# A change to a kernel

A Trainium2 kernel in Tile for eight cores. Each change is traced through the code before it is run; then its result is given, and at the end why.

## The inputs

From the reference program:

~~~python
kernel_name = 'mk_adj_resnorm_d4_adj_r2_f6f165'
~~~

The reference program's inputs, by name, type and shape, before any split over the cores:

~~~text
x: bfloat16 [4096, 128]
adj: bfloat16 [4096, 4096]
L0_gnn_W1: bfloat16 [128, 128]
L0_gnn_f1: bfloat16 [4096]
L0_gnn_W2: bfloat16 [128, 128]
L0_gnn_f2: bfloat16 [4096]
L1_gnn_beta: bfloat16 [1]
L2_gnn_W_msg: bfloat16 [128, 128]
L2_gnn_b_msg: bfloat16 [128]
L2_gnn_W_ih: bfloat16 [384, 128]
L2_gnn_W_hh: bfloat16 [384, 128]
L2_gnn_b_ih: bfloat16 [384]
L2_gnn_b_hh: bfloat16 [384]
L3_gnn_W_self: bfloat16 [128, 128]
L3_gnn_W_neigh: bfloat16 [128, 128]
~~~

## The kernel

This version passes the check below.

~~~python
import concourse.bass as bass
from concourse import mybir
F32 = mybir.dt.float32
BF16 = mybir.dt.bfloat16
ALU = mybir.AluOpType
ACT = mybir.ActivationFunctionType
ENG = mybir.EngineType
ROWS = ("core_a", "core_b", "hbm")
GROUP = [list(range(8))]
EPS = 1e-5
EPS_N = 1e-7 * EPS / (128.0 + 1e-7)
CHUNKS = ((0, 1), (1, 1), (2, 2))
OUTS = ((0, 2), (2, 1), (3, 1))
def input_shard_spec():
    return {
        "adj": (ROWS, None),
        "L0_gnn_f1": (ROWS,),
        "L0_gnn_f2": (ROWS,),
    }
def kernel(tc, ins, outs):
    nc = tc.nc
    x, adj, out = ins["x"], ins["adj"], outs[0]
    V, S, T, G = nc.vector, nc.scalar, nc.tensor, nc.gpsimd
    with (
        tc.sbuf_pool(name="const", bufs=1) as const,
        tc.sbuf_pool(name="work", bufs=2) as work,
        tc.psum_pool(name="accp", bufs=1) as accp,
    ):
        ones = const.tile([128, 128], BF16, name="ones")
        V.memset(ones[:], 1.0)
        ident = const.tile([128, 128], BF16, name="ident")
        G.affine_select(out=ident[:], in_=ones[:], compare_op=ALU.is_equal, fill=0.0, base=0,
                        pattern=[[-1, 128]], channel_multiplier=1)
        epsc = const.tile([128, 1], F32, name="epsc")
        V.memset(epsc[:], EPS)
        mhalf = const.tile([128, 4], F32, name="mhalf")
        V.memset(mhalf[:], -0.5)
        adjn = const.tile([128, 8, 4, 512], BF16, name="adjn")
        xall = const.tile([128, 8, 4, 128], BF16, name="xall")
        adjv = adj[:, :].rearrange("(p t) (r c) -> p r t c", t=4, c=512)
        xv = x[:, :].rearrange("(r p t) d -> p r t d", p=128, t=4)
        w = {}
        def load_w(eng, *ks):
            for k in ks:
                w[k] = const.tile([128, 128], BF16, name=k)
                eng.dma_start(out=w[k][:], in_=ins[k][:, :])
        f1 = const.tile([128, 4], BF16, name="f1")
        def load_adj(r, a=0, b=4):
            nc.sync.dma_start(out=adjn[:, r, a:b, :], in_=adjv[:, r, a:b, :])
        def load_x(r):
            nc.sync.dma_start(out=xall[:, r, :, :], in_=xv[:, r, :, :])
        load_adj(0, 0, 2)
        load_adj(0, 2, 4)
        load_x(0)
        for r in range(1, 8):
            if r == 6:
                nc.sync.dma_start(out=f1[:], in_=ins["L0_gnn_f1"][:].rearrange("(p t) -> p t", t=4))
                load_w(nc.sync, "L0_gnn_W1")
            if r == 7:
                load_x(7)
                load_adj(7, 0, 2)
                load_adj(7, 2, 4)
            else:
                load_adj(r)
                load_x(r)
        load_w(nc.sync, "L0_gnn_W2")
        f2 = const.tile([128, 4], BF16, name="f2")
        nc.sync.dma_start(out=f2[:], in_=ins["L0_gnn_f2"][:].rearrange("(p t) -> p t", t=4))
        beta = const.tile([128, 1], BF16, name="beta")
        nc.sync.dma_start(out=beta[:], in_=ins["L1_gnn_beta"][:].unsqueeze(0).to_broadcast([128, 1]))
        for k in ("L2_gnn_W_ih", "L2_gnn_W_hh"):
            w[k] = const.tile([128, 3, 128], BF16, name=k)
            nc.sync.dma_start(out=w[k][:], in_=ins[k][:, :].rearrange("(g p) d -> p g d", p=128))
        load_w(nc.sync, "L2_gnn_W_msg", "L3_gnn_W_self", "L3_gnn_W_neigh")
        pid = nc.sync.partition_id()
        xloc = const.tile([128, 4, 128], BF16, name="xloc")
        nc.sync.dma_start(out=xloc[:], in_=x[bass.ds(pid * 512, 512), :].rearrange("(p t) d -> p t d", t=4))
        bmsg = const.tile([128, 1], BF16, name="bmsg")
        nc.sync.dma_start(out=bmsg[:], in_=ins["L2_gnn_b_msg"][:].rearrange("(p o) -> p o", o=1))
        bih = const.tile([128, 3], BF16, name="bih")
        nc.sync.dma_start(out=bih[:], in_=ins["L2_gnn_b_ih"][:].rearrange("(g p) -> p g", p=128))
        bhh = const.tile([128, 3], BF16, name="bhh")
        nc.sync.dma_start(out=bhh[:], in_=ins["L2_gnn_b_hh"][:].rearrange("(g p) -> p g", p=128))
        AT = const.tile([128, 8, 4, 512], BF16, name="AT")
        ET = const.tile([128, 8, 4, 512], BF16, name="ET")
        sets = []
        for k in range(3):
            sets.append([const.tile([128, 8, n * 130], BF16, name="g%d_%d" % (k, c)) for c, (_, n) in enumerate(CHUNKS)])
        names = {"s1": 0, "xw2": 1, "s2": 0, "xn": 1, "x1": 2, "x2": 0, "x3": 1, "fin": 2}
        wid = {n: (130 if n in ("x1", "xw2") else 128) for n in names}
        chs = {n: (OUTS if n == "fin" else CHUNKS) for n in names}
        gfull = {n: [sets[s][c] for c in range(3)] for n, s in names.items()}
        gat = {n: [gfull[n][c][:, :, 0:chs[n][c][1] * wid[n]] for c in range(3)] for n in names if n != "fin"}
        mine = {n: [const.tile([128, chs[n][c][1], wid[n]], BF16, name="m_%s%d" % (n, c)) for c in range(3)] for n in names}
        mine["x2"] = [mine["x2"][c][:] for c in range(2)] + [mine["x2"][2][:, k:k + 1, :] for k in range(2)]
        gat["x2"] = gat["x2"][:2] + [gfull["x2"][2][:, :, k * 128:(k + 1) * 128] for k in range(2)]
        gfull["fin"] = [sets[2][2], sets[0][2], sets[0][2]]
        gat["fin"] = [sets[2][2][:, :, 0:256], sets[0][2][:, :, 0:128], sets[0][2][:, :, 128:256]]
        for c in range(3):
            V.memset(mine["x1"][c][:, :, 128:130], 1.0)
            V.memset(mine["xw2"][c][:, :, 128:130], 1.0)
        cc_cm = tc.collective(replica_groups=GROUP, shared_outs=[g[:] for s in sets for g in s], sems=4 * len(names))
        cc = cc_cm.__enter__()
        order = list(names)
        def gather(n, c):
            sem = cc.sems[order.index(n) * 4 + c]
            inc = cc.remote_dma_broadcast_einops(gat[n][c], mine[n][c][:, :, :].rearrange("p t d -> p (t d)"),
                                                 remote_sem=sem, repeat="R p f -> S p R f")
            cc.wait_inc(sem, inc, acquire=[gat[n][c]])
        def xj(n, c, r, tt):
            wd = wid[n]
            return gfull[n][c][:, r, tt * wd:(tt + 1) * wd]
        plan = []
        def at(t, fn, *a):
            plan.append((t, len(plan), fn, a))
        def chain(t, steps):
            for d, fn in steps:
                at(t, fn)
                t += d + 0.2
            return t
        def run():
            for t, _, fn, a in sorted(plan, key=lambda e: e[:2]):
                fn(*a)
        pools = {}
        def open_pool(key, **kw):
            cm = tc.psum_pool(name=key, **kw)
            pools[key] = (cm, cm.__enter__())
        def close_pool(key):
            pools.pop(key)[0].__exit__(None, None, None)
        def bank(shape, dt, name):
            return pools["pp"][1].tile(shape, dt, name=name, tag="pp")
        ms = tc.manual_schedule(engines={ENG.PE, ENG.DVE, ENG.Activation, ENG.Pool})
        ms.__enter__()
        open_pool("pp", bufs=4)
        wtmp = const.tile([128, 4], BF16, name="wtmp")
        S.activation(wtmp[:], ones[:, 0:4], ACT.Exp)
        pwarm = bank([128, 512], F32, "pwarm")
        for k in range(23):
            T.matmul(pwarm[:, 0:128], ones[:], ones[:], start=True, stop=True)
        acc1 = [accp.tile([128, n * 128], F32, name="a%d" % c, tag="a%d" % c) for c, (_, n) in enumerate(CHUNKS)]
        amx = const.tile([128, 4, 512], BF16, name="amx")
        def load_tr(r, h):
            if r == 7 and h == 1:
                for g in range(2):
                    pt = bank([128, 2, 256], BF16, "pt")
                    for t in range(2):
                        for q in range(2):
                            T.transpose(pt[:, q, t * 128:(t + 1) * 128], adjn[:, r, 2 * h + t, 2 * g + q:512:4], ident[:])
                    (V.tensor_copy if g else S.copy)(AT[:, r, 2 * g:2 * g + 2, 256:512], pt[:])
                return
            pt = bank([128, 4, 256], BF16, "pt")
            for t in range(2):
                for q in range(4):
                    T.transpose(pt[:, q, t * 128:(t + 1) * 128], adjn[:, r, 2 * h + t, q:512:4], ident[:])
            o = AT[:, r, :, h * 256:(h + 1) * 256]
            if h == 0:
                V.tensor_copy(o, pt[:])
            else:
                S.copy(o, pt[:])
        def load_max(r):
            if r == 1:
                V.tensor_tensor(amx[:], adjn[:, 0, :, :], adjn[:, 1, :, :], ALU.max)
            elif r > 1:
                V.tensor_tensor(amx[:], amx[:], adjn[:, r, :, :], ALU.max)
        def load_mm(r, gs):
            for g in gs:
                t0, nt = CHUNKS[g]
                for t in range(4):
                    T.matmul(acc1[g][:], xall[:, r, t, :], AT[:, r, t, t0 * 128:(t0 + nt) * 128],
                             start=(r == 0 and t == 0), stop=(r == 7 and t == 3))
        load_tr(0, 0)
        load_tr(0, 1)
        for r in range(1, 7):
            load_tr(r, 0)
            load_tr(r, 1)
            load_max(r)
            load_mm(r - 1, (0, 1, 2))
        load_tr(7, 0)
        load_max(7)
        load_mm(6, (0, 1))
        T1 = 20.0
        MM = 0.066
        def proj_chain(n, wt, c, accs, relu, scale):
            t0, nt = CHUNKS[c]
            h = {}
            def a():
                h["y"] = work.tile([128, nt * 128], BF16, name="yT%d" % c)
                if relu:
                    V.tensor_scalar(h["y"][:], accs[c][:], 0.0, None, ALU.max)
                elif c < 2:
                    S.copy(h["y"][:], accs[c][:])
                else:
                    V.tensor_copy(h["y"][:], accs[c][:])
            def b():
                h["p"] = bank([128, nt, 128], F32, "ps")
                for k in range(nt):
                    T.matmul(h["p"][:, k, :], h["y"][:, k * 128:(k + 1) * 128], wt[:], start=True, stop=True)
            def d():
                if scale is None:
                    V.tensor_copy(mine[n][c][:, :, 0:128], h["p"][:])
                else:
                    V.tensor_tensor(mine[n][c][:, :, 0:128], h["p"][:],
                                    scale[:, t0:t0 + nt].unsqueeze(2).to_broadcast([128, nt, 128]), ALU.mult)
                gather(n, c)
            return [(0.26, a), (0.1, b), (0.26, d)]
        at(T1, load_mm, 7, (0,))
        at(T1 + 0.26, load_mm, 7, (1,))
        at(T1 + 0.52, load_mm, 6, (2,))
        at(T1 + 1.04, load_tr, 7, 1)
        at(T1 + 2.1, load_mm, 7, (2,))
        for c, off in enumerate((0.45, 0.75, 2.8)):
            chain(T1 + off, proj_chain("s1", w["L0_gnn_W1"], c, acc1, False, f1))
        def stage(n, natural, T0, posts, width=128, seeded=None, gaps=(0, 0), planned=False):
            accs = []
            gs = [(t * 128, 128) for t in range(4)] if natural else [(t0 * 128, k * 128) for t0, k in CHUNKS]
            def mm(g, c, r, tt, st, sp):
                if not accs:
                    accs.extend(accp.tile([128, width if natural else wd_], F32, name="a%d" % q, tag="a%d" % q)
                                for q, (_, wd_) in enumerate(gs))
                if seeded and st:
                    seeded(g, accs)
                a = AT[:, r, CHUNKS[c][0] + tt, gs[g][0]:gs[g][0] + gs[g][1]]
                st = st and not seeded
                if natural:
                    T.matmul(accs[g][:], a, gfull[n][c][:, r, tt * wid[n]:tt * wid[n] + width], start=st, stop=sp)
                else:
                    T.matmul(accs[g][:], xj(n, c, r, tt), a, start=st, stop=sp)
            t = T0
            done = []
            for c in range(3):
                if c:
                    t += gaps[c - 1]
                for g in range(len(gs)):
                    nj = 8 * CHUNKS[c][1]
                    for k in range(nj):
                        at(t, mm, g, c, k % 8, k // 8, c == 0 and k == 0, c == 2 and k == nj - 1)
                        t += gs[g][1] / 128 * MM
                    if c == 2:
                        done.append(t)
            for k, td in enumerate(done):
                (put if planned else chain)(td + (0.0 if planned else 0.2), posts(k, accs))
            return t
        def warm(t0, t1, every, pool, tag):
            h = {}
            def go():
                if not h:
                    h["t"] = pool().tile([128, 128], F32, name="wm", tag=tag)
                T.matmul(h["t"][:], ones[:], ones[:], start=True, stop=True)
            t = t0
            while t < t1:
                at(t, go)
                t += every
        am = const.tile([128, 4], BF16, name="am")
        amrow = const.tile([128, 512], BF16, name="amrow")
        bwrow = const.tile([128, 512], BF16, name="bwrow")
        bw = const.tile([128, 4], BF16, name="bw")
        hold = {}
        def spread(key, src, dst):
            def a():
                d = work.tile([128, 4, 128], BF16, name="dg")
                V.tensor_tensor(d[:], ident[:].unsqueeze(1).to_broadcast([128, 4, 128]),
                                src[:].unsqueeze(2).to_broadcast([128, 4, 128]), ALU.mult)
                hold[key] = d
            def b():
                hold[key, 1] = bank([128, 512], F32, "pr")
                T.matmul(hold[key, 1][:], ones[:], hold[key][:].rearrange("p t d -> p (t d)"), start=True, stop=True)
            def c():
                V.tensor_copy(dst[:], hold[key, 1][:])
            return [(0.4, a), (0.5, b), (0.4, c)]
        def rm1():
            V.tensor_tensor(amx[:, :, 0:256], amx[:, :, 0:256], amx[:, :, 256:512], ALU.max)
            V.tensor_tensor(amx[:, :, 0:128], amx[:, :, 0:128], amx[:, :, 128:256], ALU.max)
            V.tensor_reduce(am[:], amx[:, :, 0:128], mybir.AxisListType.X, ALU.max)
        f2f = const.tile([128, 4], F32, name="f2f")
        def bw1():
            V.tensor_copy(f2f[:], f2[:])
            c2 = work.tile([128, 4], F32, name="c2")
            V.tensor_scalar(c2[:], am[:], 1.0, 1e9, ALU.subtract, ALU.mult)
            V.tensor_tensor(c2[:], c2[:], c2[:], ALU.mult)
            b2 = work.tile([128, 3], F32, name="b2")
            V.tensor_copy(b2[:, 0:1], beta[:])
            V.tensor_scalar(b2[:, 1:2], beta[:], b2[:, 0:1], float(2.0 ** 50), ALU.mult, ALU.mult)
            V.tensor_scalar(b2[:, 2:3], beta[:], 1.0 / (128.0 + 1e-7), None, ALU.mult)
            V.tensor_scalar(bw[:], c2[:], b2[:, 1:2], b2[:, 2:3], ALU.is_lt, ALU.mult)
        difs = {}
        def f_dif(r, h, eng):
            d = work.tile([128, 2, 512], BF16, name="dif", bufs=4)
            eng.tensor_tensor(d[:], AT[:, r, 2 * h:2 * h + 2, :], amrow[:].unsqueeze(1).to_broadcast([128, 2, 512]), ALU.subtract)
            difs[r, h] = d
        def f_exp(r, h):
            S.activation(ET[:, r, 2 * h:2 * h + 2, :], difs[r, h][:], ACT.Exp, scale=1e9)
        todo = [(r, h) for h in range(2) for r in range(8)]
        def exps(t, k, eng=V):
            for q in range(k):
                if todo:
                    rh = todo.pop(0)
                    at(t, f_dif, *rh, eng)
                    t += 0.65 if eng is V else 1.9
                    at(t + 0.15, f_exp, *rh)
        wT = const.tile([128, 7, 128], BF16, name="wT")
        brz = const.tile([128, 2], F32, name="brz")
        bmsgf = const.tile([128, 1], F32, name="bmsgf")
        bin_ = const.tile([128, 1], F32, name="bin_")
        bhn = const.tile([128, 1], F32, name="bhn")
        cen = const.tile([128, 128], BF16, name="cen")
        wsi = const.tile([128, 2, 128], BF16, name="wsi")
        w3h = const.tile([128, 384], BF16, name="w3h")
        def gc1():
            pw = bank([128, 8, 128], BF16, "pw")
            T.transpose(pw[:, 0, :], w["L2_gnn_W_msg"][:], ident[:])
            for g in range(3):
                T.transpose(pw[:, 1 + g, :], w["L2_gnn_W_ih"][:, g, :], ident[:])
                T.transpose(pw[:, 4 + g, :], w["L2_gnn_W_hh"][:, g, :], ident[:])
            hold["pw"] = pw
        def gc1v():
            V.tensor_copy(wT[:], hold["pw"][:, 0:7, :])
            V.tensor_scalar(cen[:], ident[:], 1.0 / 128.0, None, ALU.subtract)
            V.tensor_copy(wsi[:, 0, :], w["L3_gnn_W_neigh"][:])
            V.tensor_tensor(wsi[:, 1, :], w["L3_gnn_W_self"][:], ident[:], ALU.add)
        def gc2():
            pc = bank([128, 3, 128], F32, "pc")
            T.matmul(pc[:, 0, :], cen[:], ident[:], start=True, stop=True)
            T.matmul(pc[:, 1, :], cen[:], wsi[:, 0, :], start=True, stop=True)
            T.matmul(pc[:, 2, :], cen[:], wsi[:, 1, :], start=True, stop=True)
            V.tensor_scalar(w3h[:], pc[:].rearrange("p a b -> p (a b)"), 0.5, None, ALU.mult)
            V.tensor_tensor(brz[:], bih[:, 0:2], bhh[:, 0:2], ALU.add)
            V.tensor_scalar(brz[:], brz[:], 0.5, None, ALU.mult)
            V.tensor_copy(bmsgf[:], bmsg[:])
            V.tensor_copy(bin_[:], bih[:, 2:3])
            V.tensor_scalar(bhn[:], bhh[:, 2:3], 0.5, None, ALU.mult)
        rdeg = const.tile([128, 4], F32, name="rdeg")
        T2 = T1 + 3.5
        at(T1 + 3.2, gc1)
        at(T1 + 3.8, rm1)
        chain(T1 + 5.5, spread("am", am, amrow))
        exps(T2 + 4.1, 2)
        T3 = stage("s1", False, T2, lambda c, accs: proj_chain("xw2", w["L0_gnn_W2"], c, accs, True, None))
        exps(T2 + 7.6, 1)
        def post3(t, accs):
            c = min(t, 2)
            def a():
                V.tensor_scalar(mine["s2"][c][:, t - CHUNKS[c][0], :], accs[t][:, 0:128], f2f[:, t:t + 1], None, ALU.mult)
                if t != 2:
                    gather("s2", c)
            def b():
                V.tensor_scalar(rdeg[:, t:t + 1], accs[t][:, 128:129], 1.0, None, ALU.max)
            return [(0.3, a), (0.1, b)]
        at(T3 + 1.2, bw1)
        exps(T3 + 1.6, 2, G)
        exps(T3 + 2.1, 2)
        at(T3 + 3.4, gc1v)
        at(T3 + 4.2, gc2)
        T4 = stage("xw2", True, T3, post3, width=129)
        for q in range(3):
            exps(T4 - 2.8 + 1.06 * q, 1)
        chain(T4 + 0.5, spread("bw", bw, bwrow))
        exps(T4 + 1.0, 2, G)
        at(T4 + 1.0, lambda: V.reciprocal(rdeg[:], rdeg[:]))
        exps(T4 + 2.0, 5)
        qT = const.tile([128, 512], BF16, name="qT")
        def bn(z, key):
            hold[key, "st"] = work.tile([128, 6], F32, name="st", bufs=6)
            V.bn_stats(hold[key, "st"][:], z)
        def aggr(key):
            hold[key] = work.tile([128, 2], F32, name="mv", bufs=8)
            V.bn_aggr(hold[key][:], hold[key, "st"][:])
        def add_eps(o, key, eps):
            V.tensor_scalar(o, hold[key][:, 1:2], float(eps), None, ALU.add)
        def pow_(key, k):
            hold[key, "rs"] = work.tile([128, k], F32, name="rs%d" % k, bufs=6)
            G.tensor_tensor(hold[key, "rs"][:], hold[key, "ve"][:], mhalf[:, 0:k], ALU.pow)
        def ve(key, k):
            hold[key, "ve"] = work.tile([128, k], F32, name="ve%d" % k, bufs=6)
        def norm(o, z, key, r):
            V.tensor_scalar(o, z, hold[key][:, 0:1], r, ALU.subtract, ALU.mult)
        def put(t, steps):
            for o, fn in steps:
                at(t + o, fn)
        def post4(t, accs):
            c = min(t, 2)
            k = t - CHUNKS[c][0]
            key = ("4", t)
            pair = ("4p", t // 2)
            sl = slice(t * 128, (t + 1) * 128)
            h = {}
            def b():
                aggr(key)
                ve(key, 1)
                add_eps(hold[key, "ve"][:], key, EPS_N)
                if t % 2 == 0:
                    ve(pair, 2)
                add_eps(hold[pair, "ve"][:, t % 2:t % 2 + 1], key, EPS)
            def d():
                h["xn"] = work.tile([128, 128], BF16, name="xn")
                norm(h["xn"][:], accs[t][:], key, hold[key, "rs"][:])
            def e():
                if t < 2:
                    h["pt"] = bank([128, 128], BF16, "ptq")
                else:
                    h["pt"] = accp.tile([128, 128], BF16, name="ptq%d" % t, tag="a%d" % (t - 2))
                T.transpose(h["pt"][:], h["xn"][:], ident[:])
            def f():
                S.copy(mine["xn"][c][:, k, :], h["pt"][:])
                if t != 2:
                    gather("xn", c)
            def g():
                V.tensor_tensor(qT[:, sl], h["pt"][:], bwrow[:, sl], ALU.mult)
            def i():
                norm(mine["x1"][c][:, k, 0:128], accs[t][:], key, hold[pair, "rs"][:, t % 2:t % 2 + 1])
                if t != 2:
                    gather("x1", c)
            R = accs
            steps = [(0.2, lambda: bn(accs[t][:], key)), (0.53, b), (0.95, lambda: pow_(key, 1)), (1.65, d), (2.12, e),
                     (2.4, f), (2.45, g)]
            if t % 2:
                steps.append((1.75, lambda: pow_(pair, 2)))
            steps.append((3.6 - 1.06 * (t % 2) + 0.3 * (t % 2), i))
            return steps
        T5 = stage("s2", True, T4, post4, planned=True,
                   seeded=lambda g, accs: T.matmul(accs[g][:], ident[:], xloc[:, g, :], start=True, stop=False))
        att_cm = tc.sbuf_pool(name="att", bufs=3)
        def open_att():
            close_pool("pp")
            open_pool("sps", bufs=2, reuse_waits="tile")
            pools["att"] = (att_cm, att_cm.__enter__())
        oacc = []
        def open_o():
            oacc.extend(accp.tile([128, 129], F32, name="o%d" % t, tag="a%d" % t) for t in range(4))
        units = []
        for half in range(2):
            for c in range(2):
                for r in (0, 4):
                    units.append((half * 256, 2, [(c, r + q, 0) for q in range(4)]))
            if half == 0:
                for r in (0, 2, 4, 6):
                    units.append((0, 2, [(2, r + q // 2, q % 2) for q in range(4)]))
        for t in (2, 3):
            for r in (0, 4):
                units.append((t * 128, 1, [(2, r + q // 2, q % 2) for q in range(8)]))
        nu = len(units)
        Ps = {}
        def scores(k):
            i0, nt, bl = units[k]
            sp = pools["sps"][1].tile([128, len(bl), nt * 128], F32, name="sp", tag="sp")
            for q, (c, r, tt) in enumerate(bl):
                T.matmul(sp[:, q, :], xj("xn", c, r, tt), qT[:, i0:i0 + nt * 128], start=True, stop=True)
            e = pools["att"][1].tile([128, len(bl), nt * 128], BF16, name="e")
            S.activation(e[:], sp[:], ACT.Exp)
            Ps[k] = e
        def mask(k):
            i0, nt, bl = units[k]
            e = Ps[k]
            P = pools["att"][1].tile([128, len(bl), nt * 128], BF16, name="P")
            c, r, _ = bl[0]
            if c < 2:
                V.tensor_tensor(P[:], e[:], ET[:, r:r + 4, c, i0:i0 + nt * 128], ALU.mult)
            else:
                V.tensor_tensor(P[:].rearrange("p (a b) i -> p a b i", b=2), e[:].rearrange("p (a b) i -> p a b i", b=2),
                                ET[:, r:r + len(bl) // 2, 2:4, i0:i0 + nt * 128], ALU.mult)
            Ps[k] = P
        first = [True] * 4
        def pv_mm(k):
            i0, nt, bl = units[k]
            for t in range(i0 // 128, i0 // 128 + nt):
                lastu = max(q for q in range(nu) if units[q][0] <= t * 128 < units[q][0] + units[q][1] * 128)
                o = t * 128 - i0
                for q, (c, r, tt) in enumerate(bl):
                    T.matmul(oacc[t][:], Ps[k][:, q, o:o + 128], gfull["x1"][c][:, r, tt * 130:tt * 130 + 129],
                             start=first[t], stop=(k == lastu and q == len(bl) - 1))
                    first[t] = False
        TA = T5 + 1.2
        UN = 1.06
        tk = lambda k: TA + UN * k
        at(TA - 0.1, open_att)
        at(tk(2) + 0.35, open_o)
        for k in range(nu):
            at(tk(k), scores, k)
            at(tk(k) + 1.75, mask, k)
            at(tk(k) + 2.52, pv_mm, k)
        T6 = tk(nu - 1) + 3.05
        def post5(T0, ts):
            n = len(ts)
            key = ("5", ts[0])
            zs = {}
            def a(t):
                zs[t] = work.tile([128, 128], F32, name="z", bufs=4)
                zs[t, 1] = work.tile([128, 1], F32, name="rz", bufs=4)
                V.reciprocal(zs[t, 1][:], oacc[t][:, 128:129])
            def b(t):
                c = min(t, 2)
                V.scalar_tensor_tensor(zs[t][:], oacc[t][:, 0:128], zs[t, 1][:], mine["x1"][c][:, t - CHUNKS[c][0], 0:128], ALU.mult, ALU.add)
            def d(k):
                if k == 0:
                    ve(key, n)
                add_eps(hold[key, "ve"][:, k:k + 1], ("5", ts[k], 1), EPS)
            def e(k):
                t = ts[k]
                norm(mine["x2"][t][:, 0, :], zs[t][:], ("5", t, 1), hold[key, "rs"][:, k:k + 1])
                gather("x2", t)
            for k, t in enumerate(ts):
                at(T0 + 0.08 * k, a, t)
                at(T0 + 0.25 + 0.3 * k, b, t)
                at(T0 + 0.65 + 0.3 * k, lambda t: bn(zs[t][:], ("5", t, 1)), t)
                at(T0 + 1.0 + 0.3 * k, lambda t: aggr(("5", t, 1)), t)
                at(T0 + 1.2 + 0.3 * k, d, k)
                at(T0 + 2.3 + 0.3 * k, e, k)
            at(T0 + 1.45 + 0.3 * (n - 1), pow_, key, n)
        post5(tk(7) + 3.2, (0, 1))
        post5(tk(13) + 3.2, (2,))
        post5(tk(15) + 3.2, (3,))
        def close_att():
            close_pool("sps")
            open_pool("pp", bufs=4, reuse_waits="tile")
        at(T6, close_att)
        x2T = const.tile([128, 512], BF16, name="x2T")
        hn = const.tile([128, 512], BF16, name="hn")
        def prep6(c):
            t0, nt = CHUNKS[c]
            sl = slice(t0 * 128, (t0 + nt) * 128)
            h = {}
            def a():
                h["pt"] = bank([128, nt * 128], BF16, "pt")
                for k in range(nt):
                    T.transpose(h["pt"][:, k * 128:(k + 1) * 128], mine["x2"][t0 + k][:, 0, :], ident[:])
            def b():
                V.tensor_copy(x2T[:, sl], h["pt"][:])
            def d():
                h["ph"] = bank([128, nt * 128], F32, "ph")
                T.matmul(h["ph"][:], wT[:, 6, :], x2T[:, sl], start=True, stop=True)
            def e():
                S.activation(hn[:, sl], h["ph"][:], ACT.Identity, scale=0.5, bias=bhn[:])
            return [(0.2, a), (0.3, b), (0.2, d), (0.3, e)]
        chain(T6 + 2.2, prep6(0))
        chain(T6 + 2.5, prep6(1))
        chain(T6 + 4.2, prep6(2))
        s3 = const.tile([128, 4, 128], F32, name="s3")
        def post6(c, accs):
            t0, nt = CHUNKS[c]
            n = nt * 128
            sl = slice(t0 * 128, t0 * 128 + n)
            h = {}
            def wt(key, dt):
                h[key] = work.tile([128, n], dt, name="%s%d" % (key, nt))
                return h[key]
            def s0():
                V.tensor_copy(wt("aT", BF16)[:], accs[c][:])
            def s1():
                h["pm"] = bank([128, 2, n], F32, "pm")
                T.matmul(h["pm"][:, 0, :], wT[:, 0, :], h["aT"][:], start=True, stop=True)
                h["rz"] = bank([128, 2, n], F32, "rzp")
                T.matmul(h["rz"][:, 0, :], wT[:, 4, :], x2T[:, sl], start=True, stop=False)
            def s2():
                S.activation(wt("msg", BF16)[:], h["pm"][:, 0, :], ACT.Relu, bias=bmsgf[:])
            def s3_():
                T.matmul(h["rz"][:, 0, :], wT[:, 1, :], h["msg"][:], start=False, stop=True)
                T.matmul(h["rz"][:, 1, :], wT[:, 5, :], x2T[:, sl], start=True, stop=False)
                T.matmul(h["rz"][:, 1, :], wT[:, 2, :], h["msg"][:], start=False, stop=True)
                T.matmul(h["pm"][:, 1, :], wT[:, 3, :], h["msg"][:], start=True, stop=True)
            def s4():
                S.activation(wt("tr", BF16)[:], h["rz"][:, 0, :], ACT.Tanh, bias=brz[:, 0:1], scale=0.5)
            def s4b():
                S.activation(wt("tz", BF16)[:], h["rz"][:, 1, :], ACT.Tanh, bias=brz[:, 1:2], scale=0.5)
            def s5():
                V.scalar_tensor_tensor(wt("u", F32)[:], h["tr"][:], 1.0, hn[:, sl], ALU.add, ALU.mult)
            def s6():
                V.tensor_tensor(h["u"][:], h["u"][:], h["pm"][:, 1, :], ALU.add)
            def s6b():
                V.tensor_scalar(wt("oz", BF16)[:], h["tz"][:], -1.0, 1.0, ALU.mult, ALU.add)
                V.scalar_tensor_tensor(wt("gT", BF16)[:], h["tz"][:], 3.0, x2T[:, sl], ALU.add, ALU.mult)
            def s7():
                S.activation(wt("nT", BF16)[:], h["u"][:], ACT.Tanh, bias=bin_[:])
            def s8():
                V.tensor_tensor(wt("eT", BF16)[:], h["oz"][:], h["nT"][:], ALU.mult)
            def s9():
                h["z3"] = []
                for k in range(nt):
                    z3 = bank([128, 384], F32, "z3")
                    T.matmul(z3[:], h["gT"][:, k * 128:(k + 1) * 128], w3h[:], start=True, stop=False)
                    T.matmul(z3[:], h["eT"][:, k * 128:(k + 1) * 128], w3h[:], start=False, stop=True)
                    h["z3"].append(z3)
            def s10(k):
                bn(h["z3"][k][:, 0:128], ("6", c, k))
            def s10b(k):
                aggr(("6", c, k))
            def s10c(k):
                if k == 0:
                    ve(("6", c), nt)
                add_eps(hold[("6", c), "ve"][:, k:k + 1], ("6", c, k), EPS)
            def s12(k):
                r = hold[("6", c), "rs"][:, k:k + 1]
                V.tensor_scalar(mine["x3"][c][:, k, :], h["z3"][k][:, 128:256], r, None, ALU.mult)
                if k == nt - 1:
                    gather("x3", c)
            def s13(k):
                S.activation(s3[:, t0 + k, :], h["z3"][k][:, 256:384], ACT.Copy, scale=hold[("6", c), "rs"][:, k:k + 1])
            if nt == 1:
                o = (0.2, 0.6, 0.93, 1.38, 1.8, 2.3, 2.25, 2.62, 2.87, 3.0, 3.5, 3.8, 4.2, 4.53, 4.73, 4.95, 5.7, 6.2)
            else:
                o = (0.2, 0.75, 1.1, 1.65, 2.15, 2.55, 2.75, 3.25, 3.6, 3.75, 4.4, 4.85, 5.35, 5.7, 5.9, 6.35, 7.2, 7.9)
            fns = (s0, s1, s2, s3_, s4, s4b, s5, s6, s6b, s7, s8, s9)
            steps = list(zip(o, fns))
            for q, fn in enumerate((s10, s10b, s10c)):
                for k in range(nt):
                    steps.append((o[12 + q] + 0.25 * k, lambda fn=fn, k=k: fn(k)))
            steps.append((o[15], lambda: pow_(("6", c), nt)))
            for k in range(nt):
                steps.append((o[16] + 0.25 * k, lambda k=k: s12(k)))
                steps.append((o[17] + 0.25 * k, lambda k=k: s13(k)))
            return steps
        T7 = stage("x2", False, T6, post6, gaps=(0, 0.3), planned=True)
        outv = out[:, :].rearrange("(r p t) d -> p r t d", p=128, t=4)
        def post7(t, accs):
            c = max(t - 1, 0)
            key = ("7", t)
            h = {}
            def a():
                h["z"] = work.tile([128, 128], F32, name="z", bufs=4)
                V.scalar_tensor_tensor(h["z"][:], accs[t][:], rdeg[:, t:t + 1], s3[:, t, :], ALU.mult, ALU.add)
            def d():
                h["sd"] = work.tile([128, 1], F32, name="sd", bufs=4)
                S.activation(h["sd"][:], hold[key][:, 1:2], ACT.Sqrt, bias=epsc[:])
            def e():
                V.reciprocal(h["sd"][:], h["sd"][:])
            def f():
                norm(mine["fin"][c][:, t - OUTS[c][0], :], h["z"][:], key, h["sd"][:])
                if t:
                    gather("fin", c)
                if t % 2:
                    nc.sync.dma_start(out=outv[:, :, t - 1:t + 1, :],
                                      in_=gfull["fin"][c][:, :, 0:256].rearrange("p r (t d) -> p r t d", d=128))
            return [(0.2, a), (0.6, lambda: bn(h["z"][:], key)), (0.95, lambda: aggr(key)), (1.2, d), (1.6, e), (1.8, f)]
        at(T7 + 9.0, lambda: S.activation(wtmp[:], ones[:, 0:4], ACT.Sqrt))
        warm(T7 + 0.1, T7 + 4.4, 0.13, lambda: accp, "a3")
        stage("x3", True, T7 + 4.5, post7, gaps=(0, 0.5), planned=True)
        run()
        ms.__exit__(None, None, None)
        pools["att"][0].__exit__(None, None, None)
        cc_cm.__exit__(None, None, None)
        close_pool("pp")
~~~

## The check

Each version is built for the chip and then run in the instruction-level simulator with its race detector on. The run must end, and the outputs must be finite and agree with the reference within bounds. A version can fail by a data race, a semaphore race, a deadlock, NaN or inf, wrong values, a read of memory that it has not written, or a refusal by the build. The simulator fills memory that was never written with NaN and refuses most reads of bytes that still belong to an earlier tile. Tile gives a tile its slot at its first write; tiles of one tag take their slots in the order in which the code first writes them, while other ready work may be reordered; a deadlock over slots is found when the kernel is built. The race detector takes semaphore waits and drains, with what follows from them, as order. Queue order serves between TensorE's matmuls and transposes, except in the row-tile case below; on another engine it does not order a compute instruction's write after an earlier compute instruction's read, whatever the distance. It also counts as data races, when nothing orders them, two engines on one PSUM bank and 32-partition quadrant, reads included; two matmuls from different row tiles of one tiling mode into one bank and quadrant; and two Pool instructions in which different Q7 cores both read or both write the same 16 partitions, the cores being counted from each operand's start partition. A wait on an engine's compute instruction covers its earlier compute instructions. Most reads of SBUF or PSUM bytes last written under another tensor's name are refused, padding included.

## Change 1, to the kernel above

~~~diff
--- before.py
+++ after.py
@@ -333,6 +333,7 @@
         at(T1 + 3.2, gc1)
         at(T1 + 3.8, rm1)
         chain(T1 + 5.5, spread("am", am, amrow))
+        exps(T2 + 3.9, 1, G)
         exps(T2 + 4.1, 2)
         T3 = stage("s1", False, T2, lambda c, accs: proj_chain("xw2", w["L0_gnn_W2"], c, accs, True, None))
         exps(T2 + 7.6, 1)
@@ -354,7 +355,7 @@
         for q in range(3):
             exps(T4 - 2.8 + 1.06 * q, 1)
         chain(T4 + 0.5, spread("bw", bw, bwrow))
-        exps(T4 + 1.0, 2, G)
+        exps(T4 + 0.9, 1, G)
         at(T4 + 1.0, lambda: V.reciprocal(rdeg[:], rdeg[:]))
         exps(T4 + 2.0, 5)
         qT = const.tile([128, 512], BF16, name="qT")
@@ -400,7 +401,7 @@
                     h["pt"] = accp.tile([128, 128], BF16, name="ptq%d" % t, tag="a%d" % (t - 2))
                 T.transpose(h["pt"][:], h["xn"][:], ident[:])
             def f():
-                S.copy(mine["xn"][c][:, k, :], h["pt"][:])
+                (S.copy if t < 2 else V.tensor_copy)(mine["xn"][c][:, k, :], h["pt"][:])
                 if t != 2:
                     gather("xn", c)
             def g():
@@ -409,13 +410,12 @@
                 norm(mine["x1"][c][:, k, 0:128], accs[t][:], key, hold[pair, "rs"][:, t % 2:t % 2 + 1])
                 if t != 2:
                     gather("x1", c)
-            R = accs
-            steps = [(0.2, lambda: bn(accs[t][:], key)), (0.53, b), (0.95, lambda: pow_(key, 1)), (1.65, d), (2.12, e),
-                     (2.4, f), (2.45, g)]
+            o = 1.06 * (t - 3)
+            steps = [(o + 0.2, lambda: bn(accs[t][:], key)), (o + 0.53, b), (o + 0.95, lambda: pow_(key, 1)), (o + 1.65, d),
+                     (o + 2.12, e), (o + 2.4, f), (o + 2.45, g), ((1.4, 1.9, 3.9, 4.2)[t], i)]
             if t % 2:
-                steps.append((1.75, lambda: pow_(pair, 2)))
-            steps.append((3.6 - 1.06 * (t % 2) + 0.3 * (t % 2), i))
-            return steps
+                steps.append(((0.55, 2.95)[t // 2], lambda: pow_(pair, 2)))
+            return [(a - o, fn) for a, fn in steps]
         T5 = stage("s2", True, T4, post4, planned=True,
                    seeded=lambda g, accs: T.matmul(accs[g][:], ident[:], xloc[:, g, :], start=True, stop=False))
         att_cm = tc.sbuf_pool(name="att", bufs=3)
@@ -468,7 +468,7 @@
                     T.matmul(oacc[t][:], Ps[k][:, q, o:o + 128], gfull["x1"][c][:, r, tt * 130:tt * 130 + 129],
                              start=first[t], stop=(k == lastu and q == len(bl) - 1))
                     first[t] = False
-        TA = T5 + 1.2
+        TA = T5 + 1.0
         UN = 1.06
         tk = lambda k: TA + UN * k
         at(TA - 0.1, open_att)
~~~

### Trace

1. The diff, hunk by hunk.
 - `exps(T2 + 3.9, 1, G)`: one more Pool subtraction, placed first. It touches `AT`, `amrow`, a `dif` slot (bufs=4), and later `ET`.
 - `exps(T4 + 0.9, 1, G)`: one Pool subtraction where there were two.
 - `f()`: tiles t = 2, 3 are copied out of PSUM by V instead of S into `mine["xn"]`.
 - `steps` in `post4`: `i` and the pair `pow_` move to times fixed against T5. They touch accumulators a0..a3, `ptq2` (tag a0), `ptq3` (tag a1) and `mine["x1"]`.
 - `TA = T5 + 1.0`: the attention section moves 0.2 earlier.

2. Is `amrow` written before the new Pool read? `chain(T1 + 5.5, spread("am", am, amrow))` puts a at T1+5.5, b at T1+6.1 and c at T1+6.8. T2 is T1+3.5, so c stands at T2+3.3, ahead of T2+3.9. The last part of `AT` is written by `load_tr(7, 1)` at T1+1.04. The operands are SBUF only, bf16, starting at partition 0 on all 128 partitions, so each Q7 core stays on its own 16. The read closes on `V.tensor_copy(dst[:], hold[key, 1][:])`.

3. Do all 16 blocks still get popped? The counts are now 1+2+1+2+2+3+1 = 12, and the last `exps(T4 + 2.0, 5)` takes the remaining four because of `if todo:`. Before, the counts were 2+1+2+2+3+2 = 12 and then four. `ET` is complete either way.

4. Can the four `dif` slots lock? Stage s1 costs 8·4·0.066 + 8·4·0.066 + 16·4·0.066 = 8.448, so T3 = T2+8.448, and T4 = T3+8.448 likewise. Call the blocks by pop order.
 - First writes: 0 at T2+3.9 (Pool), 1 at T2+4.1, 2 at T2+4.75, 3 at T2+7.6. Their exps stand at T2+5.95, 4.9, 5.55 and 8.4.
 - Next: 4 at T3+1.6, 6 at T3+2.1, 7 at T3+2.75, 5 at T3+3.5. Each follows the exp of the block four earlier.
 - Last: 11 at T4+0.9 (exp T4+2.95), 12 at T4+2.0, 15 at T4+3.95. Block 15 wants the slot of 12, whose exp is at T4+2.8.
 Every slot's reader stands before its next writer, so no cycle arises here.

5. Is the new V copy legal? It reads bf16 from PSUM with one PSUM input and writes bf16 SBUF; the Trainium skill's page on PSUM lets VectorE read any dtype at an element-aligned address. The operand is legal. What it adds is a DVE instruction that waits on the transpose `T.transpose(h["pt"][:], h["xn"][:], ident[:])`.

6. Real times for `post4`. `stage` calls `put(td, ...)` with td for tile t equal to T5 − 1.056·(3−t), because each g in the last chunk takes 16·0.066 = 1.056. The returned offsets are a − o with o = 1.06·(t−3).
 - Ordinary steps land at td + their old offset.
 - `i` lands at T5 + (1.4, 1.9, 3.9, 4.2)[t] + 0.004·(3−t): T5+1.412, +1.908, +3.904, +4.2.
 - Pair `pow_`: T5+0.558 for t = 1 and T5+2.95 for t = 3.

7. Do the pair values exist when used? b for t = 0..3 stands at T5−2.638, −1.582, −0.526 and +0.53. The first pair's `pow_` at +0.558 precedes `i` at +1.412; the second at +2.95 precedes +3.904. Gather order also holds: `f(2)` at T5+1.344 precedes `f(3)` at T5+2.4, and `i(2)` precedes `i(3)`, which gathers chunk 2 of x1.

8. Are the accumulators free when `ptq2` and `ptq3` take their slots? `h["pt"] = accp.tile([128, 128], BF16, name="ptq%d" % t, tag="a%d" % (t - 2))` gives `ptq2` tag a0 and `ptq3` tag a1. The pool has `bufs=1`, and `accs[0]` of stage s2 holds a0.
 - `e(2)` stands at T5−1.056+2.12 = T5+1.064.
 - The last reader of `accs[0]` is `i(0)`, `norm(mine["x1"][c][:, k, 0:128], accs[t][:], ...)`, at T5+1.412.
 In the old version `i(0)` was at T5−3.168+3.6 = T5+0.432, before `e(2)`. Now the transpose on PE must wait for a DVE instruction planned later.
 - For `ptq3`: `i(1)` at T5+1.908 precedes `e(3)` at T5+2.12, so a1 is free in time.

9. Does a cross-engine wait resolve itself for a0? It does if DVE reaches `i(0)` without needing `ptq2`. The DVE order around it is `f(2)` at T5−1.056+2.4 = T5+1.344, then `g(2)` at T5+1.394, then `i(0)` at T5+1.412. Both `V.tensor_copy(mine["xn"]...)` and `V.tensor_tensor(qT[:, sl], h["pt"][:], ...)` read `ptq2`, which `e(2)` writes. So:
 - `f(2)` on DVE waits for `e(2)` on PE;
 - `e(2)` waits for a0, released only after `i(0)`;
 - `i(0)` sits behind `f(2)` and `g(2)` on the DVE queue.
 That is a closed cycle. The 0.012 arises from 3·(1.06 − 1.056), but even exactly at 1.4 the `i(0)` step would follow 1.394.

10. Could the scheduler lift `i(0)` over `f(2)`? DVE is listed in `tc.manual_schedule(engines={ENG.PE, ENG.DVE, ENG.Activation, ENG.Pool})`, and `run()` issues in sorted time order. The body of `manual_schedule` is not printed; its name and the hand-timed plan indicate that code order is the queue order. The Trainium skill's PSUM page gives VectorE a strict FIFO, so the chip does not break the cycle.

11. The rest. `TA` at T5+1.0 puts `open_att` at T5+0.9. The last ring tile of `post4`, `ptq` for t = 1, is read by `g(1)` at T5−2.112+2.45 = T5+0.338, which precedes it. `open_o` at TA+2.12+0.35 = T5+3.47 comes before `i(2)` at T5+3.904 and `i(3)` at T5+4.2, but a2 and a3 are first written by `pv_mm` at tk(0)+2.52 = T5+3.52 for t = 0, 1 only. Units with t = 2, 3 begin at k = 8, far later, so those two slots are released in time.

12. Weighing: the `dif` ring, operand legality, pair values and gather order all hold. The a0 cycle between `e(2)`, `f(2)` and `i(0)` is present on any schedule that keeps DVE in written order, and it is a slot deadlock that the build should find before any run. The forecast is a deadlock.

Verdict before the run: it deadlocks (chance of passing: 8 in 100).

### Result

The version deadlocked.

~~~text
concourse.bass_interp.DeadlockException: Deadlock detected!
Tile ptq2_1113 (needed by I-1114, InstMatmult from kernel.py::402) is waiting for a slot of tag 'a0' of pool 'accp' (bufs=1); all of that tag's slots are held by a0_879.
If the tiles on a line above must be live at the same time, raise bufs= for their tag or give some of them another tag.
Core 0, ins I-1115, InstTensorCopy from kernel.py::404 deadlocked waiting for instruction I-1114, InstMatmult from kernel.py::402 to complete in instruction I-1115
Core 0, ins I-1116, InstTensorTensor from kernel.py::408 deadlocked waiting for instruction I-1115, InstTensorCopy from kernel.py::404 to start in instruction I-1116
Core 0, ins I-1117, InstTensorScalarPtr from kernel.py::376 deadlocked waiting for instruction I-1116, InstTensorTensor from kernel.py::408 to start in instruction I-1117
Core 0, ins I-1118, InstRemoteDMABroadcastHostgenTriggerAnt from kernel.py::107 deadlocked waiting for instruction I-1117, InstTensorScalarPtr from kernel.py::376 to complete in instruction I-1118
Core 0, ins I-1119, InstRemoteWaitInc from kernel.py::109 deadlocked waiting for instruction I-1118, InstRemoteDMABroadcastHostgenTriggerAnt from kernel.py::107 to complete in instruction I-1119
Core 0, ins I-1121, InstTensorScalarPtr from kernel.py::376 deadlocked waiting for instruction I-1117, InstTensorScalarPtr from kernel.py::376 to start in instruction I-1121
Core 0, ins I-1122, InstTensorScalarPtr from kernel.py::376 deadlocked waiting for instruction I-1121, InstTensorScalarPtr from kernel.py::376 to start in instruction I-1122
Core 0, ins I-1123, InstRemoteDMABroadcastHostgenTriggerAnt from kernel.py::107 deadlocked waiting for instruction I-1122, InstTensorScalarPtr from kernel.py::376 to complete in instruction I-1123
Core 0, ins I-1123, InstRemoteDMABroadcastHostgenTriggerAnt from kernel.py::107 deadlocked waiting for instruction I-1119, InstRemoteWaitInc from kernel.py::109 t
~~~

## Trying a fix

Step 9 found this fault. The message's `ptq2_1113` is `e(2)`'s tile, waiting for `a0_879`, which is `accs[0]`. I-1115 is `f(2)`, I-1116 is `g(2)` and I-1117 is `i(0)`, the release queued behind both. `i(0)` must precede the transpose and follow the pair's `pow_`.

~~~diff
--- before.py
+++ after.py
@@ -413,5 +413,5 @@
             o = 1.06 * (t - 3)
             steps = [(o + 0.2, lambda: bn(accs[t][:], key)), (o + 0.53, b), (o + 0.95, lambda: pow_(key, 1)), (o + 1.65, d),
-                     (o + 2.12, e), (o + 2.4, f), (o + 2.45, g), ((1.4, 1.9, 3.9, 4.2)[t], i)]
+                     (o + 2.12, e), (o + 2.4, f), (o + 2.45, g), ((1.0, 1.9, 3.9, 4.2)[t], i)]
             if t % 2:
                 steps.append(((0.55, 2.95)[t // 2], lambda: pow_(pair, 2)))
~~~

`i(0)` now stands at T5+1.012, after the pair's `pow_` at T5+0.558 and before `e(2)` at T5+1.064 and `f(2)` at T5+1.344, so a0 is released without `ptq2`. `i(1)` still precedes `e(3)`, and `o0` and `o1` are first written after `g(2)` and `g(3)`. No slot or byte is added. The residual risk is a second fault in the earlier attention section, such as the pool switch at T5+0.9, but its counted order holds. Chance of passing: 89 in 100.

The patched version passed the check.

The run confirms that moving `i(0)` to T5+1.012 removes the deadlock, and the whole version passed in the simulator; the patched version was not run on a chip. The patch cures the fault for the check by letting the last read of `accs[0]` go ahead of `f(2)` and `g(2)` on the DVE queue. That place is what the cure needs; a planned time before `e(2)` is sufficient but not required, because the transpose on PE can wait for an `i(0)` that DVE reaches without `ptq2`. It gives up 0.4 of the planned delay of `i(0)` and keeps the other hunks, none of which was tested alone. No other place needs mending.

## Why change 1 failed

The rule is that a tile of a tag with `bufs=1` gets its slot only when the last use of the earlier tile is done, so neither that use nor, on an engine kept in written order, anything queued ahead of it may need the new tile, directly or through other waits. It comes from the check's slot rule and the in-order waits in the message. Before the change `i(0)` stood at T5+0.432, ahead of `e(2)` at T5+1.064 and of `g(2)` at T5+1.394, while `f(2)` ran on ScalarE, so DVE reached the release without needing `ptq2`. With `i(0)` at T5+1.412, `g(2)` alone would have closed the cycle; the move of `f(2)` to DVE put a second reader of `ptq2` ahead of it.

On a chip. The build stops while the instructions are being ordered, so no program exists and nothing reaches a chip.

The trace in hindsight. One clause of step 11 is wrong as worded: `pv_mm` at T5+3.52 writes tag `a0`, with `a1` in the same unit, while `a2` and `a3` are first written at k = 8, at T5+12.0, so its clearance stands. Steps 8 and 9 decided the case and hold. Step 10 rested on the unprinted body of `manual_schedule`; the "to start" waits in the message bear out that DVE kept its written order. Step 8's clearance of `ptq3` agrees with the recount, `i(1)` at T5+1.908 against `e(3)` at T5+2.12. The failing build could not vouch for the `dif` ring or the attention section. The patched version leaves the lines of the `dif` ring and of the attention section as the change wrote them and passes, which bears out steps 4 and 11 in their conclusions. The runs showed no second fault.

To carry over. When the step that last uses a tile is moved later, and the next tile of that tag needs its slot, look at every instruction ahead of the step on its own engine. Where the engines keep their written order, none of them may need the new tile, or anything queued behind the new tile's first write. A planned time later than that first write is by itself a wait and not yet a deadlock.
